# A change to a kernel

A Trainium2 kernel in Tile. Each change is traced through the code before it is run; then its result is given, and at the end why.

## The inputs

From the reference program:

~~~python
kernel_name = 'mk_gnn_preln_d1_gnn_r8_0cdbfd'
_drawn_inputs = setup_inputs
def setup_inputs(seed: int=0):
    np.random.seed(seed)
    _w = jnp.asarray
    def _rec_inputs():
        import jax
        import jax.numpy as jnp
        _gk = jax.random.key(seed)
        x = -0.0008691 + 1 * jax.random.normal(jax.random.fold_in(_gk, 1), (6250, 128), jnp.float32)
        _s = jax.random.randint(jax.random.fold_in(_gk, 2), (100000,), 0, 6250, jnp.int32)
        _d = jax.random.randint(jax.random.fold_in(_gk, 3), (100000,), 0, 6250, jnp.int32)
        _loop = jnp.arange(6250, dtype=jnp.int32)
        src = jnp.concatenate([_s, _d, _loop])
        dst = jnp.concatenate([_d, _s, _loop])
        _o = jnp.argsort(dst, stable=True)
        src = src[_o]
        dst = dst[_o]
        return (x, src, dst)
    x, src, dst = _rec_inputs()
    def _L0_gnn_setup():
        import jax, jax.numpy as jnp
        import numpy as np
        N_NODES = 1250
        N_EDGES = 80000
        IN_CH = 128
        OUT_CH = 128
        key = jax.random.key(seed)
        k1, k2, k3, k4 = jax.random.split(key, 4)
        x = jax.random.normal(k1, (N_NODES, IN_CH), dtype=jnp.float32)
        edge_index = jax.random.randint(k2, (2, N_EDGES), 0, N_NODES, dtype=jnp.int64)
        bound = 1.0 / np.sqrt(2 * IN_CH)
        W = jax.random.uniform(k3, (OUT_CH, 2 * IN_CH), dtype=jnp.float32, minval=-bound, maxval=bound)
        b = jax.random.uniform(k4, (OUT_CH,), dtype=jnp.float32, minval=-bound, maxval=bound)
        return {'x': x, 'W': W, 'b': b, 'edge_index': edge_index}
    _L0_gnn_all = _L0_gnn_setup()
    _L0_gnn_in = {k: v for k, v in _L0_gnn_all.items() if k in ('W', 'b')}
    del _L0_gnn_all
    return {'x': x, 'src': src, 'dst': dst, 'L0_gnn_W': _L0_gnn_in['W'], 'L0_gnn_b': _L0_gnn_in['b']}
def setup_inputs(seed=0):
    import zlib
    import numpy as np
    out = dict(_drawn_inputs(seed))
    spreads = {}
    factors = {}
    for name, (base, spread) in spreads.items():
        noise = np.random.default_rng([zlib.crc32(name.encode()), seed]).standard_normal(out[name].shape)
        drawn = base * np.exp(spread * noise) if base else spread * noise
        out[name] = jnp.asarray(drawn.astype(out[name].dtype))
    for name, factor in factors.items():
        out[name] = (out[name] * factor).astype(out[name].dtype)
    return out
~~~

## The kernel

This version passes the check below. Parts that the changes do not touch are left out, as marked.

~~~python
import math
from contextlib import ExitStack
import concourse.bass as bass
import concourse.tile as tile
from concourse import mybir
from concourse.masks import make_identity
F32 = mybir.dt.float32
F32R = mybir.dt.float32r
BF16 = mybir.dt.bfloat16
F16 = mybir.dt.float16
I32 = mybir.dt.int32
I16 = mybir.dt.int16
AF = mybir.ActivationFunctionType
ALU = mybir.AluOpType
PSUM = bass.MemoryType.PSUM
DRAM = bass.MemoryType.DRAM
P = 128
FMAX = float.fromhex("0x1.fffffep+127")
FMAXR = float.fromhex("0x1.ffep+127")
VMAX = 1.0e30
WMAX = 1.0e30
EPS = 1e-5
MAGIC = 12582912.0
L = 125
LD = 49
WIN = 1792
NBLK = WIN // P
REST = 512
PT = 411
NS = 432
POS = 44
U = 8
GB = 5
TL = 10
PL = TL // 2
SLOTS = 4
MID = 62
ONE = 50
SQ = 64
WN = 14
def divisor_near(n, target, most):
    return min((d for d in range(1, most + 1) if n % d == 0), key=lambda d: abs(d - target))
def gnn_kernel(tc, x, src, dst, W, b, out):
    nc = tc.nc
    N, C = x.shape
    E = src.shape[0]
    Q = N // L
    assert C == P and Q * L == N and Q <= ONE and P * LD >= N and E >= WIN
    SB = divisor_near(E, max(math.isqrt(E), 1 + E // 400), 2048)
    NB = E // SB
    assert NB <= 512
    NG = NS // U
    assert NS % U == 0
    GQ = 10
    LASTD = N - (P - 1) * LD
    PARTS = ((0, 112), (112, L))
    deg = E / N
    near = [min(max(round((P * i + P / 2) / deg - WN / 2), 0), LD - WN) for i in range(NBLK)]
    XD = LD - 3 * P * NBLK * 2 // (4 * C)
    V = nc.vector
    G_ = nc.gpsimd
    A_ = nc.scalar
    T_ = nc.tensor
    def at(ap, offset, pattern):
        return bass.AP(tensor=ap.tensor, offset=ap.offset + offset, ap=pattern)
    def gather(o, table, idx):
        G_.indirect_dma_start(out=o, out_offset=None, in_=table,
                              in_offset=bass.IndirectOffsetOnAxis(ap=idx, axis=0))
    with ExitStack() as ctx:
        const = ctx.enter_context(tc.tile_pool(name="const", bufs=1))
        dram = ctx.enter_context(tc.tile_pool(name="dram", bufs=1, space=DRAM))
        Bt = dram.tile([N + 1, C], F32, name="Bt")
        XA = dram.tile([N, C], F32, name="XA")
        ZC = 257
        NZ = -(-(PT * (P - 1) + NS) // (P * ZC))
        ODD = NZ * P * ZC
        assert ODD >= P * REST
        Lt = dram.tile([2 * ODD, 1], F32, name="Lt")
        Sz = dram.tile([2 * Q - 1, P], F16, name="Sz")
        Sm = dram.tile([2 * Q - 1, P], F16, name="Sm")
        So = dram.tile([2, P], F16, name="So")
        M = dram.tile([P * (NS + 1), C], F32, name="M")
        M_v = M.rearrange("(k p) c -> p k c", p=P)
        bad = const.tile([1, 1], I32, name="bad")
        ident = const.tile([P, P], F32, name="ident")
        wT = const.tile([P, 2 * C], F32, name="wT")
        bb = const.tile([L, C], F32, name="bb")
        eps = const.tile([L, 1], F32, name="eps")
        with ExitStack() as body:
            body.enter_context(tc.manual_schedule())
            keep = body.enter_context(tc.tile_pool(name="keep", bufs=1))
            identb = keep.tile([P, P], BF16, name="identb")
            nid = keep.tile([P, P], F32R, name="nid")
            Bp = keep.tile([L + 1, 2, Q, C], F32R, name="Bp")
            Sel = keep.tile([P, Q, P], F16, name="Sel")
            acc = keep.tile([P, Q * (L + 1)], F32, name="acc")
            IQ = keep.tile([P, Q, NBLK], BF16, name="IQ")
            IW = keep.tile([P, WN, NBLK], BF16, name="IW")
            IL = keep.tile([P, LD, NBLK], BF16, name="IL")
            T3 = keep.tile([P, 3, P, NBLK], BF16, name="T3")
            TQ, TD, TV = (T3[:, i] for i in range(3))
            Vb = [keep.tile([P, 512], F16, name=f"Vb{i}") for i in range(2)]
            Vsq = keep.tile([P, 512], F32, name="Vsq")
            zero = keep.tile([P, 2 * ZC], BF16, name="zero")
            rows = keep.tile([P, GB, U, C], F32, name="rows")
# ... lines 106 to 110 left out
            HX = keep.tile([P, Q * C], F32, name="HX")
            hx16 = HX.bitcast(BF16)
            lists = keep.tile([P, WIN // 2 + REST], F32, name="lists")
            ridx, slim = lists[:, :NS].bitcast(I32), lists[:, NS:2 * NS]
            sdl = lists[:, WIN // 2:]
            badc = keep.tile([P, 24], F32, name="badc")
            ones = keep.tile([P, P], F32, name="ones")
            nbias = keep.tile([P, LD + 1], F32, name="nbias")
            ends = keep.tile([P, LD + 1], F32, name="ends")
            has = keep.tile([P, LD], F32, name="has")
            part = keep.tile([P, LD], F32, name="part")
            S0 = keep.tile([P, 1], F32, name="S0")
            last_e = keep.tile([P, LD], I32, name="last_e")
            lane = keep.tile([P, 1], F32, name="lane")
            shift_c = keep.tile([P, 3], F32, name="shift_c")
# ... lines 126 to 129 left out
            SLOT = (P + 2 * WN) * NBLK
            NLP = P // 2
            def build(u):
                o = (u % SLOTS) * SLOT
                OHQ = hx16[:, o:o + P * NBLK].rearrange("p (q b) -> p q b", b=NBLK)
                o += P * NBLK
                w = WN
                if u == NLP - 1:
                    o, w = SLOTS * SLOT, LD
                OHD = hx16[:, o:o + 2 * w * NBLK].rearrange("p (l w b) -> p l w b", w=w, b=NBLK)
                hots[u] = [OHQ, OHD]
                iw = IW if w == WN else IL
                def over(T, n):
                    return T[:, 2 * u:2 * u + 2].rearrange("p l (o b) -> p l o b", o=1).to_broadcast([P, 2, n, NBLK])
                def cmp_q(a, z):
                    iq = IQ[:, a:z].rearrange("p (o q) b -> p o q b", o=1).to_broadcast([P, 2, z - a, NBLK])
                    oh = at(OHQ, a * NBLK, [list(OHQ.ap[0]), [SQ * NBLK, 2], [NBLK, z - a], [1, NBLK]])
                    V.tensor_tensor(oh, over(TQ, z - a), iq, ALU.is_equal)
                def cmp_d():
                    i = iw.rearrange("p (o w) b -> p o w b", o=1).to_broadcast([P, 2, w, NBLK])
                    V.tensor_tensor(OHD, over(TD, w), i, ALU.is_equal)
                def mul_d():
                    V.tensor_tensor(OHD, OHD, over(TV, w), ALU.mult)
                return [cmp_d, mul_d, lambda: cmp_q(0, 25), lambda: cmp_q(25, Q)]
            def mats(u, b0, b1, ps_v):
                t, lp = divmod(u, PL)
                n = cols[t]
                if lp == 0 and b0 == 0:
                    pvs[t] = ps_v[0].tile([P, 512], F32, name=ps_v[1])
                    T_.matmul(pvs[t][:, :n], zero[:, :P], zero[:, :n], start=True, stop=True)
                OHQ, OHD = hots[u]
# ... lines 161 to 166 left out
            def values(t, a, z):
                z = min(z, cols[t] // (2 * LD))
                pv, v, f = (m[:, :cols[t]].rearrange("q (p l d) -> q l p d", l=2, d=LD) for m in (pvs[t], Vb[t % 2], Vsq))
                for l in range(2):
                    r = slice(SQ * l, SQ * l + Q)
                    A_.activation(f[SQ:SQ + Q, l, a:z], pv[r, l, a:z], AF.Square, bias=shift_c[r, 1:2])
                    A_.activation(v[:Q, l, a:z], pv[r, l, a:z], AF.Identity, bias=shift_c[r, 0:1])
                w = slice(a * 2 * LD, z * 2 * LD)
                A_.activation(Vb[t % 2][SQ:SQ + Q, w], Vsq[SQ:SQ + Q, w], AF.Identity, bias=shift_c[SQ:SQ + Q, 2:3])
            Gt = [None] * NG
            state = {"gathered": 0, "ran": 0, "prev": None}
            def gather_group():
                i = state["gathered"]
                state["gathered"] = i + 1
                G = rows[:, i % GB]
                Gt[i] = G
                for j in range(U):
                    k = i * U + j
                    gather(G[:, j], Bt[:, :], ridx[:, k:k + 1])
            def stream_step():
# ... lines 187 to 191 left out
                G = Gt[i]
# ... lines 193 to 198 left out
            def more_rows(to):
                while True:
                    if state["gathered"] < NG and state["ran"] > (state["gathered"] - GB) * U + U:
                        gather_group()
                        continue
                    if state["ran"] < min(to, NS, state["gathered"] * U):
                        stream_step()
                        continue
                    break
            with ExitStack() as pre:
                pool = pre.enter_context(tc.tile_pool(name="pre", bufs=1))
                ps_d = pre.enter_context(tc.tile_pool(name="ps_d", bufs=1, space=PSUM))
                ps_t = pre.enter_context(tc.tile_pool(name="ps_t", bufs=2, space=PSUM))
                ps_m = pre.enter_context(tc.tile_pool(name="ps_m", bufs=2, space=PSUM))
                dup_ = ps_d.tile([P, 4, 512], F32, name="dup").rearrange("p b n -> p (b n)")
                dup, spare = dup_[:, :WIN], dup_[:, WIN:]
                lasts_i = pool.tile([1, NB], I32, name="lasts_i")
                with nc.allow_non_contiguous_dma(reason="one element of each block"):
                    A_.dma_start(lasts_i, at(dst, SB - 1, [[E, 1], [SB, NB]]))
                w_sb = pool.tile([P, 2 * C], F32, name="w_sb")
                nc.sync.dma_start(w_sb, W)
                nc.sync.dma_start(bb, at(b, 0, [[0, L], [1, C]]))
                bsrc = pool.tile([33, C], F32, name="bsrc")
# ... lines 222 to 227 left out
                def load_x(q0):
                    for p0, p1 in PARTS:
                        nc.sync.dma_start(xs[p0:p1, q0:q0 + GQ], x_l[p0:p1, q0:q0 + GQ])
                def after(e, a, q0):
                    e.tensor_copy(xs[:1, q0, :1], a[:1, :1])
                    if a.shape[0] == P:
                        e.tensor_copy(xs[96:L, q0, :1], a[96:L, :1])
                    load_x(q0)
# ... lines 236 to 241 left out
                thr = pool.tile([P, 1], F32, name="thr")
                KA = pool.tile([P, 64 + WIN], I16, name="KA")
                KB = pool.tile([P, 64 + WIN], I16, name="KB")
                negr = pool.tile([1, C], F32, name="negr")
                odd_i = pool.tile([P, 1], I32, name="odd_i")
                odd = pool.tile([P, 1], F32, name="odd")
                tri = pool.tile([P, P], F32, name="tri")
                rows_ = pool.tile([1, 4, P], F16, name="rows")
                crow = pool.tile([1, 2, P], F32, name="crow")
                shifts = pool.tile([P, 3], F32, name="shifts")
                onesb = pool.tile([P, 1], BF16, name="onesb")
# ... lines 253 to 266 left out
                G_.iota(lane, pattern=[[1, 1]], base=0, channel_multiplier=1, allow_small_or_imprecise_dtypes=True)
                for i, v in enumerate((float(L - MID), L - MID + 0.5, -0.25)):
                    G_.memset(shift_c[:, i:i + 1], v)
                G_.memset(onesb, 1.0)
                G_.iota(IQ, pattern=[[1, Q], [0, NBLK]], base=0, channel_multiplier=0, allow_small_or_imprecise_dtypes=True)
                G_.iota(IL, pattern=[[1, LD], [0, NBLK]], base=1, channel_multiplier=0, allow_small_or_imprecise_dtypes=True)
                V.memset(badc, 0.0)
                V.memset(KA[:, :64], -1.0)
                V.memset(KB[:, :64], -1.0)
                V.tensor_copy(identb, ident)
                nidb = pool.tile([P, P], BF16, name="nidb")
                V.tensor_scalar_mul(nid, ident, -1.0)
                V.tensor_scalar_mul(nidb, ident, -1024.0)
                V.tensor_scalar(odd_i, odd_i, 1, None, op0=ALU.bitwise_and)
                V.tensor_scalar(odd, odd_i, float(ODD), None, op0=ALU.mult)
                lasts_f = eqs[1][:1].bitcast(F32)[:, :NB]
                A_.copy(lasts_f, lasts_i)
                p = ps_m.tile([P, 512], F32, name="pm")
                T_.matmul(p[:, :NB], ones[:1, :], lasts_f, start=True, stop=True)
                junk = eqs[0]
                below = pool.tile([P, 1], F32, name="below")
                below_i = pool.tile([P, 1], I32, name="below_i")
                within = pool.tile([P, 1], F32, name="within")
                begin = pool.tile([P, 1], F32, name="begin")
                begin_i = pool.tile([P, 1], I32, name="begin_i")
                V.tensor_scalar(junk[:, :NB], p[:, :NB], thr, None, op0=ALU.is_lt, op1=ALU.add, accum_out=below)
                V.tensor_scalar_min(below, below, float(NB - 1))
                V.tensor_copy(below_i, below)
                blk = swin[:, :SB]
                gather(blk, dst.rearrange("(b s) -> b s", s=SB), below_i[:, 0:1])
                big = pool.tile([P, WIN], F32, name="big")
                blk_f = big[:, :SB]
                stats = pool.tile([L, Q, 6], F32, name="stats")
                mv = pool.tile([L, Q, 2], F32, name="mv")
                rstd = pool.tile([L, Q], F32, name="rstd")
                nmr = pool.tile([L, Q], F32, name="nmr")
                def moments(q0, q1):
                    for q in range(q0, q1):
                        V.bn_stats(stats[:, q], xs[:, q])
                    for q in range(q0, q1):
                        V.bn_aggr(mv[:, q], stats[:, q])
                def roots(q0, q1):
                    A_.activation(rstd[:, q0:q1], mv[:, q0:q1, 1], AF.Sqrt, bias=eps)
                def scales(q0, q1):
                    r = rstd[:, q0:q1]
                    V.reciprocal(r, r)
                    V.scalar_tensor_tensor(nmr[:, q0:q1], mv[:, q0:q1, 0], -1.0, r, op0=ALU.mult, op1=ALU.mult)
                w12 = pool.tile([P, C], F32, name="w12")
                bsel = pool.tile([P, L], F32R, name="bsel")
                brow = pool.tile([P, 2, C], F32R, name="brow")
                whi = pool.tile([P, 2 * C], F32R, name="whi")
                wlo = pool.tile([P, 2 * C], F32R, name="wlo")
                V.tensor_sub(w12, w_sb[:, :C], w_sb[:, C:])
                p = ps_m.tile([P, 512], F32, name="pm")
# ... lines 321 to 334 left out
                V.tensor_copy(blk_f, blk)
                V.tensor_scalar(junk[:, :SB], blk_f, thr, None, op0=ALU.is_lt, op1=ALU.add, accum_out=within)
                V.scalar_tensor_tensor(begin, below, float(SB), within, op0=ALU.mult, op1=ALU.add)
                V.tensor_scalar_min(begin, begin, float(E - WIN))
                V.tensor_copy(begin_i, begin)
                dwin = pool.tile([P, WIN], I32, name="dwin")
                gather(swin, src.rearrange("(e o) -> e o", o=1), begin_i[:, 0:1])
                gather(dwin, dst.rearrange("(e o) -> e o", o=1), begin_i[:, 0:1])
                scales(0, GQ)
                nthr = pool.tile([P, 1], F32, name="nthr")
# ... lines 345 to 351 left out
                for i in range(NBLK):
                    G_.iota(IW[:, :, i], pattern=[[1, WN]], base=near[i] + 1, channel_multiplier=0,
                            allow_small_or_imprecise_dtypes=True)
                G_.iota(nbias, pattern=[[-2, LD + 1]], base=-1, channel_multiplier=0,
                        allow_small_or_imprecise_dtypes=True)
                G_.memset(none, -FMAX)
                G_.affine_select(out=tri, in_=ones, compare_op=ALU.is_gt, fill=0.0, base=0, pattern=[[1, P]],
                                 channel_multiplier=-1)
                G_.iota(kk, pattern=[[1, REST]], base=1, channel_multiplier=0, allow_small_or_imprecise_dtypes=True)
                for q0 in range(GQ, Q, GQ):
                    after(G_, dwin, q0)
                zf = zero.bitcast(F32)
                for o in (0, ODD):
# ... lines 365 to 382 left out
                NP_ = Q // 2
                steps = [dict() for _ in range(NP_)]
                lhl = [pool.tile([P, 2, 2 * C], F32R, name=f"lhl{i}") for i in range(2)]
                def bo_of(k):
                    g, i = divmod(2 * k, GQ)
                    a = bos[:L, (g % 2) * GQ * C:(g % 2 + 1) * GQ * C].rearrange("l (q c) -> l q c", c=C)
                    return a, a[:, i:i + 2], i
                def slot(i, k):
                    a = (lw, *lhl)[i][:, k % 2]
                    return a.rearrange("l (j c) -> l j c", c=C)
                def ln_scale(k):
                    for j in range(2):
                        q = 2 * k + j
                        A_.activation(slot(0, k)[:L, j], xs[:, q], AF.Relu, scale=rstd[:, q:q + 1], bias=nmr[:, q:q + 1])
                def ln_turn(k):
                    st = steps[k]
                    st["pt"] = ps_t.tile([P, 2, P], F32, name="pt")
                    for j in range(2):
                        T_.matmul(st["pt"][:, j, :L + 1], slot(0, k)[:L + 1, j], ident[:L + 1, :L + 1], start=j == 0,
                                  stop=True, is_transpose=True, skip_group_check=True)
                    A_.copy(slot(1, k)[:, :, :L + 1], st["pt"][:, :, :L + 1])
                def ln_low(k):
                    st = steps[k]
                    T_.matmul(st["pt"][:, :, :L + 1], nid, slot(1, k)[:, :, :L + 1], start=False, stop=True,
                              skip_group_check=True)
                    A_.copy(slot(2, k)[:, :, :L + 1], st["pt"][:, :, :L + 1])
                def ln_mul(k):
                    st = steps[k]
                    st["pm"] = ps_m.tile([P, 2, 2 * C], F32, name="pm")
                    T_.matmul(st["pm"][:L, :, C:], bsel, brow, start=True, stop=True, skip_group_check=True)
                    for j in range(2):
                        hi, lo = (slot(i, k)[:, j, :L] for i in (1, 2))
                        for a, w in ((hi, whi), (hi, wlo), (lo, whi), (lo, wlo)):
                            T_.matmul(st["pm"][:L, j], a, w, start=False, stop=True, skip_group_check=True)
                    bo, b2, i = bo_of(k)
                    A_.copy(Bp[:L, 0, 2 * k:2 * k + 2], st["pm"][:L, :, :C])
                    A_.copy(b2, st["pm"][:L, :, :C])
                    A_.copy(xs[:, 2 * k:2 * k + 2], st["pm"][:L, :, C:])
                    if i + 2 == GQ:
                        q0 = 2 * k + 2 - GQ
                        for p0, p1 in PARTS:
                            nc.sync.dma_start(Bt_l[p0:p1, q0:q0 + GQ], bo[p0:p1])
                            G_.dma_start(XA_l[p0:p1, q0:q0 + GQ], xs[p0:p1, q0:q0 + GQ], accum_op=ALU.add)
                def ln_rest(k):
                    st = steps[k]
                    T_.matmul(st["pm"][:L, :, :C], nid[:L, :L], Bp[:L, 0, 2 * k:2 * k + 2], start=False, stop=True,
                              skip_group_check=True)
                    A_.copy(Bp[:L, 1, 2 * k:2 * k + 2], st["pm"][:L, :, :C])
                ln_steps = NP_ + 4
                state["ln"] = 0
                def ln_to(n):
                    while state["ln"] < min(n, ln_steps):
                        k = state["ln"]
                        state["ln"] = k + 1
                        for f, d in ((ln_rest, 4), (ln_mul, 3), (ln_low, 2), (ln_turn, 1), (ln_scale, 0)):
                            if 0 <= k - d < NP_:
                                f(k - d)
                dlc = pool.tile([P, WIN], BF16, name="dlc")
                selfm = KB[:, :WIN].bitcast(BF16)
                v16 = lists[:, :WIN // 2].bitcast(BF16)
                q16 = pool.tile([P, WIN], BF16, name="q16")
                out_ = TV.rearrange("p s b -> p (s b)")
                V.tensor_scalar(big, swin, (1 - Q) * 0.5, 1.0 / Q, op0=ALU.add, op1=ALU.mult)
                V.tensor_scalar(v16, big, MAGIC, -MAGIC, op0=ALU.add, op1=ALU.add)
                V.scalar_tensor_tensor(q16, v16, float(-Q), swin, op0=ALU.mult, op1=ALU.add)
                V.tensor_scalar(dlc, dwin, nthr, 0.5, op0=ALU.add, op1=ALU.max)
                V.tensor_scalar_min(dlc, dlc, LD + 0.5)
                V.scalar_tensor_tensor(KA[:, 64:], dlc, 128.0, q16, op0=ALU.mult, op1=ALU.add)
                V.tensor_copy(KB[:, 64:], KA[:, 63:63 + WIN])
                ln_to(4)
                A_.activation(out_, dlc, AF.Square, bias=shifts[:, 0:1])
                A_.activation(out_, out_, AF.Relu, bias=shifts[:, 1:2])
                sl16 = sh_.bitcast(BF16)[:, :WIN]
                A_.activation(sl16, swin, AF.Identity, bias=nthr)
                srci = big.bitcast(I32)
                A_.activation(srci, swin, AF.Identity, bias=1.0)
                worth = v16
                A_.activation(worth, v16, AF.Identity, bias=shifts[:, 2:3])
                def turned(s_, t):
                    for b0 in range(0, NBLK, 8):
                        g = min(8, NBLK - b0)
                        pt = ps_t.tile([P, 8, P], BF16, name="ptb", tag="pt")
                        for j in range(g):
                            T_.transpose(pt[:, j], s_[:, (b0 + j) * P:(b0 + j + 1) * P], identb)
                        A_.copy(t[:, :, b0:b0 + g], pt[:, :g].rearrange("p b l -> p l b"))
                def count(m, e, first=False, last=False):
                    for c0 in range(0, WIN, 512):
                        c1 = min(c0 + 512, WIN)
                        T_.matmul(dup[:, c0:c1], m, e[:, c0:c1], start=first, stop=last)
                for s in range(1, POS + 1):
                    e = eqs[s % 3]
                    if s in (12, 24):
                        turned(*((q16, TQ) if s == 12 else (dlc, TD)))
                    if s == POS:
                        V.memset(e[:, :POS], 0.0)
                        V.tensor_tensor(e[:, POS:], dlc[:, POS:], dlc[:, :WIN - POS], ALU.is_equal)
                    else:
                        i1 = KB[:, 65 - s:65 - s + WIN] if s % 2 else KA[:, 64 - s:64 - s + WIN]
                        V.tensor_tensor(e, KA[:, 64:], i1, ALU.is_equal)
                    count(identb, e, first=s == 1)
                    for g, s0 in ((1, 1), (2, 9), (3, 17), (4, 25)):
                        if s == s0:
                            moments(g * GQ, (g + 1) * GQ)
                            roots(g * GQ, (g + 1) * GQ)
                        if s == s0 + 2:
                            scales(g * GQ, (g + 1) * GQ)
                    ln_to(4 + 14 * max(s - 3, 0) // (POS - 6))
                V.tensor_tensor(selfm, dlc, sl16, ALU.is_equal)
                count(nidb, out_)
                count(nidb, selfm, last=True)
                A_.mul(pk, dlc, 8192.0)
                G_.tensor_tensor(pk, pk, srci, ALU.add)
                ln_to(ln_steps - 4)
                res = KA[:, :WIN].bitcast(BF16)
                csum = big
                V.tensor_scalar(res, dup, 0.0, None, op0=ALU.is_gt)
                first = out_
                A_.activation(first, dup, AF.Square)
                A_.activation(first, first, AF.Relu, scale=-1.0, bias=1.0)
                move = dup.bitcast(I32)
                V.tensor_tensor_scan(csum, onesb.to_broadcast([P, WIN]), res, 0.0, op0=ALU.add, op1=ALU.subtract)
                V.scalar_tensor_tensor(sh_, csum, float(1 << 19), res, op0=ALU.mult, op1=ALU.mult)
                nres = pool.tile([P, 1], F32, name="nres")
                ncap = pool.tile([P, 1], F32, name="ncap")
                V.tensor_tensor(pk, pk, sh_, ALU.bitwise_or)
                V.tensor_scalar(nres, csum[:, WIN - 1:WIN], -1.0, float(WIN), op0=ALU.mult, op1=ALU.add)
                V.tensor_scalar_min(ncap, nres, float(REST))
                T_.matmul(spare[:, :1], tri, ncap, start=True, stop=True)
                ln_to(ln_steps)
                where_i = pool.tile([P, 1], I32, name="where_i")
                for i in range(11):
                    s = 1 << i
                    if s >= WIN:
                        break
                    parts = ((0, WIN - s),)
                    if s == 512:
                        parts = ((0, REST), (1024, min(1024 + REST, WIN - s)))
                    elif s == 1024:
                        parts = ((0, REST),)
                    for a, z in parts:
                        V.tensor_scalar(move[:, a:z], pk[:, a + s:z + s], 1 << (19 + i), None, op0=ALU.bitwise_and)
                        V.copy_predicated(pk[:, a:z], move[:, a:z], pk[:, a + s:z + s])
                    if i == 8:
                        V.tensor_scalar_add(S0, spare[:, :1], 0.0)
                        V.tensor_tensor(where_i, S0, odd, ALU.add)
                lv, lf = big[:, :REST], big[:, REST:2 * REST]
                li, ld = sh_[:, :REST], sh_[:, REST:2 * REST]
                V.tensor_scalar(ld, pk[:, :REST], 13, 63, op0=ALU.logical_shift_right, op1=ALU.bitwise_and)
                V.tensor_tensor(lf[:, 1:], ld[:, 1:], ld[:, :REST - 1], ALU.not_equal)
                V.memset(lf[:, :1], 1.0)
                V.tensor_scalar(li, pk[:, :REST], 8191, None, op0=ALU.bitwise_and)
                V.scalar_tensor_tensor(lf, lf, 0.5, li, op0=ALU.subtract, op1=ALU.mult)
                V.scalar_tensor_tensor(lv, kk, nres, lf, op0=ALU.is_le, op1=ALU.mult)
                G_.indirect_dma_start(out=Lt[:, :], out_offset=bass.IndirectOffsetOnAxis(ap=where_i[:, 0:1], axis=0),
                                      in_=lv, in_offset=None)
                pl = [big[:, 2 * REST:2 * REST + NS], KA.bitcast(F32)[:, :NS]]
                for a, o in zip(pl, (0, ODD)):
                    nc.sync.dma_start(a, at(Lt, o, [[PT, P], [1, NS]]))
                val = q16
                V.tensor_tensor(val, first, worth, ALU.mult)
                turned(val, TV)
                V.tensor_scalar(li.bitcast(F32), kk, nres, 63.0, op0=ALU.is_gt, op1=ALU.mult)
                V.tensor_tensor(sdl, ld, li.bitcast(F32), ALU.max)
                V.memset(acc[:, N:], 0.0)
                for v in Vb:
                    G_.memset(v[96:], 0.0)
                    G_.memset(v[32:64], 1.0)
                for i in range(SLOTS):
                    for o in (Q, SQ + Q):
                        V.memset(hx16[:, i * SLOT + o * NBLK:i * SLOT + (o + SQ - Q) * NBLK], 0.0)
                V.tensor_tensor(pl[0], pl[0], pl[1], ALU.add)
                V.tensor_scalar_mul(slim, pl[0], -2.0)
                V.scalar_tensor_tensor(ridx, slim, -1.0, slim, op0=ALU.mult, op1=ALU.max)
                V.tensor_scalar_mul(slim, slim, 1.0e34)
                for _ in range(GB):
# ... lines 558 to 564 left out
                    for f in build(u):
                        f()
                    mats(u, 0, NBLK, (ps_m, "pm"))
                values(0, 3, PL)
                for f in build(PL):
                    f()
                same, junk = KA[:, :WIN].bitcast(BF16), KB[:, :WIN].bitcast(BF16)
                V.tensor_tensor(same[:, 1:], dlc[:, 1:], dlc[:, :WIN - 1], ALU.not_equal)
                V.tensor_tensor(same[:, 1:], same[:, 1:], selfm[:, :WIN - 1], ALU.mult)
                V.tensor_scalar(same[:, :1], dlc[:, WIN - 1:], float(LD), None, op0=ALU.is_le)
                V.tensor_tensor(same[:, :1], same[:, :1], selfm[:, WIN - 1:], ALU.mult)
                A_.activation(same, same, AF.Copy, accum_out=badc[:, 8:9])
                V.scalar_tensor_tensor(junk[:, 1:], dwin[:, 1:], 1.0, dwin[:, :WIN - 1], op0=ALU.mult, op1=ALU.is_lt,
                                       accum_out=badc[:, 0:1])
                V.tensor_scalar(badc[:, 1:2], nres, float(REST), None, op0=ALU.is_gt)
                fin_ = KB.bitcast(F32)[:, :2 * C]
                def bounded(t, n_, m_, c):
                    for v, op, o in ((VMAX, ALU.is_lt, badc[:m_, c:c + 1]), (-VMAX, ALU.is_gt, badc[:m_, c + 1:c + 2])):
                        V.tensor_scalar(fin_[:m_, :n_], t, v, None, op0=op, op1=ALU.add, accum_out=o)
                        V.tensor_scalar(o, o, -1.0, float(n_), op0=ALU.mult, op1=ALU.add)
                nrow = pool.tile([1, P], F32, name="nrow")
                p = ps_m.tile([P, 512], F32, name="pm")
                T_.matmul(p[:1, :P], begin, ident, start=True, stop=True)
                T_.matmul(p[:1, P:2 * P], ncap, ident, start=True, stop=True)
                V.tensor_copy(nrow, p[:1, P:2 * P])
                V.tensor_tensor(nrow[:, :P - 1], nrow[:, :P - 1], nrow[:, 1:], ALU.add)
                V.tensor_scalar(nrow[:, :P - 1], nrow[:, :P - 1], float(REST), None, op0=ALU.is_lt, op1=ALU.add,
                                accum_out=badc[:1, 10:11])
                one_row = KB[:1].bitcast(F32)
                bs = one_row[:, 512:512 + 2 * P - 1]
                V.tensor_copy(bs[:, :P], p[:1, :P])
                V.tensor_tensor(bs[:, P:], bs[:, 1:P], bs[:, :P - 1], ALU.subtract)
                V.tensor_scalar(one_row[:, :P - 1], bs[:, P:], float(WIN), None, op0=ALU.is_ge, op1=ALU.add,
                                accum_out=badc[:1, 3:4])
                V.tensor_scalar(badc[:1, 4:5], bs[:, P - 1:P], float(E - WIN), None, op0=ALU.is_lt)
                V.tensor_scalar(badc[:1, 6:7], bs[:, 0:1], 0.0, None, op0=ALU.is_gt)
                fl = pool.tile([P, 2 * NBLK], F32, name="fl")
                dl_b = dlc.rearrange("p (b s) -> p b s", s=P)
                V.tensor_tensor(fl[:, :NBLK], dl_b[:, :, 0], IW[:, 0], ALU.is_lt)
                V.tensor_scalar_min(fl[:, NBLK:], dl_b[:, :, P - 1], float(LD))
                V.tensor_tensor(fl[:, NBLK:], fl[:, NBLK:], IW[:, WN - 1], ALU.is_gt)
                V.tensor_reduce(badc[:, 9:10], fl, axis=mybir.AxisListType.X, op=ALU.add)
                V.tensor_scalar(fl[:, :1], thr, float((P - 2) * LD), None, op0=ALU.is_lt)
                V.tensor_tensor(badc[:, 9:10], badc[:, 9:10], fl[:, :1], ALU.mult)
                V.tensor_scalar(fl[:, :1], thr, float((P - 1) * LD), None, op0=ALU.is_lt)
                V.tensor_scalar(fl[:, :1], fl[:, :1], float(LD - LASTD), float(LASTD), op0=ALU.mult, op1=ALU.add)
                V.tensor_tensor(badc[:, 8:9], badc[:, 8:9], fl[:, :1], ALU.not_equal)
                bounded(mv[:, :, 1], Q, L, 16)
                bounded(w_sb, 2 * C, P, 18)
                bounded(bb, C, L, 20)
            with ExitStack() as main:
                fin1 = main.enter_context(tc.tile_pool(name="fin1", bufs=1))
                mid = ExitStack()
                mid2 = mid.enter_context(ExitStack())
                ohp = mid2.enter_context(tc.tile_pool(name="ohp", bufs=5))
                two = mid2.enter_context(tc.tile_pool(name="two", bufs=2))
                ps_z = mid2.enter_context(tc.tile_pool(name="ps_z", bufs=3, space=PSUM))
                ps_s = mid2.enter_context(tc.tile_pool(name="ps_s", bufs=2, space=PSUM))
                ps_v = mid2.enter_context(tc.tile_pool(name="ps_v", bufs=1, space=PSUM))
                plan = {}
                def at_pair(t, i, f):
                    plan.setdefault((t, i), []).append(f)
# ... lines 627 to 637 left out
                        def piece(u=u, j=j):
                            if j == 0:
                                plan[u] = build(u)
                            plan[u][j]()
                        at_pair(t, 5 * r + j, piece)
                pairs = [(t, i) for t in range(len(tiles)) for i in range(0, Q, 2)]
                def one_hots(t, i):
                    n = cols[t]
                    both = []
                    for j in range(2):
                        z = ps_z.tile([P, 512], F32, name="z")
                        oh = ohp.tile([L + 1, TL * LD], F32R, name="oh")
                        T_.matmul(z[:, :n], Sel[:, Q - 1 - i - j], Vb[t % 2][:, :n], start=True, stop=True)
                        A_.activation(oh[:, :n], z[:L + 1, :n], AF.Relu)
                        both.append(oh)
                    return both
                def self_edges(q0):
                    pt = ps_z.tile([P, 512], F32, name="z")[:, :2 * (L + 1)].rearrange("c (j l) -> c j l", l=L + 1)
                    for j in range(2):
                        for e in range(2):
                            T_.matmul(pt[:, j], Bp[:L, e, q0 + j], nid[:L, :L + 1], start=e == 0, stop=e == 1)
                    A_.activation(acc[:, :N].rearrange("c (l q) -> c l q", q=Q)[:, :, q0:q0 + 2],
                                  pt[:, :, :L].rearrange("c j l -> c l j"), AF.Copy, scale=-1.0)
                oh = one_hots(*pairs[0])
                acc2 = None
                dump = fin1.tile([P, REST], BF16, name="dump")
                two_ = fin1.tile([P, LD], F32, name="two_")
# ... lines 665 to 669 left out
                xa0 = fin1.tile([P, XD, C], F32, name="xa")
                xa1 = t3f[:, :(LD - XD) * C].rearrange("p (d c) -> p d c", c=C)
                def xa_of(d0, d1):
                    return xa0[:, d0:d1] if d1 <= XD else xa1[:, d0 - XD:d1 - XD]
                def load_xa(d0, d1):
                    for e, d2, d3, p0, p1 in ((nc.sync, d0, min(d1, LASTD), 0, 112), (A_, d0, min(d1, LASTD), 112, P),
                                              (nc.sync, max(d0, LASTD), d1, 0, 112), (A_, max(d0, LASTD), d1, 112, P - 1)):
                        if d2 < d3:
                            e.dma_start(xa_of(d2, d3)[p0:p1],
                                        at(XA, (p0 * LD + d2) * C, [[LD * C, p1 - p0], [1, (d3 - d2) * C]]))
                def steps_until(k):
                    return min(NS, NS * max(k + 1 - wait, 0) // (until - wait))
                for k, (t, i) in enumerate(pairs):
                    n = cols[t]
                    c0 = tiles[t][0] * LD
                    if i == 0:
                        acc2 = two.tile([P, 2, TL * LD], F32, name="acc2")
                    for f in plan.get((t, i // 2), ()):
                        f()
                    nxt = one_hots(*pairs[k + 1]) if k + 1 < len(pairs) else None
                    ps = ps_s.tile([P, 2, 512], F32, name="ps")
                    for j in range(2):
# ... lines 692 to 699 left out
                    elif i == 0:
                        o = acc[:, c0:c0 + n].rearrange("c (o n) -> c o n", o=1).to_broadcast([P, 2, n])
                        V.tensor_tensor(a, ps[:, :, :n], o, ALU.max)
                    else:
                        V.tensor_tensor(a, a, ps[:, :, :n], ALU.max)
                    more_rows(steps_until(k))
                    oh = nxt
                    if k == Q // 2 - 1:
                        V.tensor_tensor(acc[:, c0:c0 + n], acc[:, c0:c0 + n], acc2[:, 0, :n], ALU.max)
                        V.tensor_tensor(acc[:, c0:c0 + n], acc[:, c0:c0 + n], acc2[:, 1, :n], ALU.max)
                    elif i == Q - 2:
                        V.tensor_tensor(acc[:, c0:c0 + n], acc2[:, 0, :n], acc2[:, 1, :n], ALU.max)
                    if i == 0 and t in (len(tiles) // 2, len(tiles) - 1):
                        load_xa(*((0, XD) if t < len(tiles) - 1 else (XD, LD)))
                    if t in (1, 2):
                        c = (t - 1) * (Q // 2) + i // 2
                        A_.activation(dump, sdl, AF.Sign, scale=2.0, bias=nbias[:, c:c + 1], accum_out=ends[:, c:c + 1])
                    if t == 3 and i == 0:
                        V.tensor_scalar(ends, ends, -0.5, 0.5 * REST, op0=ALU.mult, op1=ALU.add)
                        V.tensor_scalar(ends, ends, S0, None, op0=ALU.add)
                        s_, e_ = ends[:, :LD], ends[:, 1:]
                        V.tensor_tensor(has, e_, s_, ALU.is_gt)
                        V.tensor_scalar(part, s_, float(-(PT // 2)), 1.0 / PT, op0=ALU.add, op1=ALU.mult)
                        V.tensor_scalar(part, part, MAGIC, -MAGIC, op0=ALU.add, op1=ALU.add)
                        V.tensor_scalar(part, part, float(P - 1), None, op0=ALU.min)
                        V.scalar_tensor_tensor(e_, part, float(-PT), e_, op0=ALU.mult, op1=ALU.add)
                        V.tensor_tensor(e_, e_, has, ALU.mult)
                        V.tensor_scalar(two_, e_, float(NS), None, op0=ALU.is_gt, op1=ALU.add, accum_out=badc[:, 11:12])
                        V.tensor_scalar(e_, e_, float(NS), None, op0=ALU.min)
                        V.tensor_scalar(part, part, 0.0, lane, op0=ALU.max, op1=ALU.subtract)
                        V.tensor_tensor(part, part, has, ALU.mult)
                        V.tensor_scalar(part, part, lane, None, op0=ALU.add)
                        V.scalar_tensor_tensor(has, e_, float(P), part, op0=ALU.mult, op1=ALU.add)
                        V.tensor_copy(last_e, has)
                    if state["ran"] == NS and len(Rg) == 1:
# ... lines 735 to 741 left out
                fin = mid.enter_context(tc.tile_pool(name="fin", bufs=1))
                ps_f = mid.enter_context(tc.tile_pool(name="ps_f", bufs=4, space=PSUM))
                p = ps_f.tile([P, 4, P], F32, name="pf")
                T_.matmul(p[:1, 0, :24], ones[:, :1], badc, start=True, stop=True)
                bsum = fin.tile([1, 1], F32, name="bsum")
                V.tensor_reduce(bsum, p[:1, 0, :24], axis=mybir.AxisListType.X, op=ALU.add)
                V.tensor_copy(bad, bsum)
                acc_v = acc[:, :P * LD].rearrange("c (p d) -> c d p", d=LD)
                for R, (d0, d1) in zip(Rg, groups):
                    for j0 in range(d0, d1, 4):
                        j1 = min(j0 + 4, d1)
                        p = ps_f.tile([P, 4, P], F32, name="pf")
# ... lines 754 to 767 left out
        EB = divisor_near(E, P, P)
        beyond = nc.values_load(bad[0:1, 0:1], min_val=0, max_val=1 << 24)
        with tc.If(beyond > 0):
            with tc.tile_pool(name="any", bufs=1) as pool, tc.tile_pool(name="any2", bufs=2) as work, \
                    tc.tile_pool(name="ps_a", bufs=2, space=PSUM) as ps_a:
                BT = pool.tile([P, N], F32, name="BT")
                best = pool.tile([P, N], F32, name="best")
                V.memset(best, -FMAX)
                for n in range(Q):
                    t = work.tile([L, C], F32, name="t")
                    nc.sync.dma_start(t, Bt[1 + n * L:1 + (n + 1) * L, :])
                    p = ps_a.tile([P, P], F32, name="pa")
                    T_.transpose(p[:, :L], t, ident[:L, :L])
                    V.tensor_copy(BT[:, n * L:(n + 1) * L], p[:, :L])
                sd = pool.tile([1, 2, EB], I32, name="sd")
# ... lines 783 to 790 left out
                for n in range(Q):
                    R = work.tile([L, C], F32, name="R")
                    a = work.tile([L, C], F32, name="a")
                    xo = work.tile([L, C], F32, name="xo")
                    none = work.tile([L, C], F32, name="none")
                    mask = work.tile([L, C], I32, name="mask")
                    st = work.tile([L, 8], F32, name="st")
                    hT = work.tile([P, P], F32, name="hT")
# ... lines 799 to 804 left out
                    p = ps_a.tile([P, P], F32, name="pa")
                    T_.transpose(p[:, :L], a, ident[:L, :L])
                    A_.activation(hT[:, :L], p[:, :L], AF.Relu)
                    p = ps_a.tile([P, P], F32, name="pa")
                    T_.matmul(p[:L], hT[:, :L], wT[:, C:], start=True, stop=True)
                    V.tensor_tensor(a, p[:L], bb, ALU.add)
                    p = ps_a.tile([P, P], F32, name="pa")
# ... lines 812 to 818 left out
_INS = ["x", "src", "dst", "L0_gnn_W", "L0_gnn_b"]
def kernel(**inputs):
# ... lines 821 to 825 left out
    for name in _INS:
        a = np.ascontiguousarray(inputs[name])
        arrays[f"in_{name}"] = a
        args.append(nc.dram_tensor(f"in_{name}", a.shape, mybir.dt.from_np(a.dtype), kind="ExternalInput").ap())
    args.append(nc.dram_tensor("out_x", inputs["x"].shape, F32, kind="ExternalOutput").ap())
# ... lines 831 to 835 left out
~~~

## The check

Each version is built for the chip and then run in the instruction-level simulator with its race detector on. The run must end, and the outputs must be finite and agree with the reference within bounds. A version can fail by a data race, a semaphore race, a deadlock, NaN or inf, wrong values, a read of memory that it has not written, or a refusal by the build. The simulator fills memory that was never written with NaN and refuses most reads of bytes that still belong to an earlier tile. Tile gives a tile its slot at its first write; tiles of one tag take their slots in the order in which the code first writes them, while other ready work may be reordered; a deadlock over slots is found when the kernel is built. The race detector takes semaphore waits and drains, with what follows from them, as order. Queue order serves between TensorE's matmuls and transposes, except in the row-tile case below; on another engine it does not order a compute instruction's write after an earlier compute instruction's read, whatever the distance. It also counts as data races, when nothing orders them, two engines on one PSUM bank and 32-partition quadrant, reads included; two matmuls from different row tiles of one tiling mode into one bank and quadrant; and two Pool instructions in which different Q7 cores both read or both write the same 16 partitions, the cores being counted from each operand's start partition. A wait on an engine's compute instruction covers its earlier compute instructions. Most reads of SBUF or PSUM bytes last written under another tensor's name are refused, padding included.

## Change 1, to the kernel above

~~~diff
--- before.py
+++ after.py
@@ -438,10 +438,9 @@
                             if 0 <= k - d < NP_:
                                 f(k - d)
                 dlc = pool.tile([P, WIN], BF16, name="dlc")
-                selfm = KB[:, :WIN].bitcast(BF16)
                 v16 = lists[:, :WIN // 2].bitcast(BF16)
                 q16 = pool.tile([P, WIN], BF16, name="q16")
-                out_ = TV.rearrange("p s b -> p (s b)")
+                out_ = selfm = TV.rearrange("p s b -> p (s b)")
                 V.tensor_scalar(big, swin, (1 - Q) * 0.5, 1.0 / Q, op0=ALU.add, op1=ALU.mult)
                 V.tensor_scalar(v16, big, MAGIC, -MAGIC, op0=ALU.add, op1=ALU.add)
                 V.scalar_tensor_tensor(q16, v16, float(-Q), swin, op0=ALU.mult, op1=ALU.add)
@@ -454,8 +453,7 @@
                 A_.activation(out_, out_, AF.Relu, bias=shifts[:, 1:2])
                 sl16 = sh_.bitcast(BF16)[:, :WIN]
                 A_.activation(sl16, swin, AF.Identity, bias=nthr)
-                srci = big.bitcast(I32)
-                A_.activation(srci, swin, AF.Identity, bias=1.0)
+                A_.activation(big, swin, AF.Identity, bias=1.0)
                 worth = v16
                 A_.activation(worth, v16, AF.Identity, bias=shifts[:, 2:3])
                 def turned(s_, t):
@@ -471,35 +469,30 @@
                         T_.matmul(dup[:, c0:c1], m, e[:, c0:c1], start=first, stop=last)
                 for s in range(1, POS + 1):
                     e = eqs[s % 3]
-                    if s in (12, 24):
-                        turned(*((q16, TQ) if s == 12 else (dlc, TD)))
                     if s == POS:
                         V.memset(e[:, :POS], 0.0)
                         V.tensor_tensor(e[:, POS:], dlc[:, POS:], dlc[:, :WIN - POS], ALU.is_equal)
                     else:
                         i1 = KB[:, 65 - s:65 - s + WIN] if s % 2 else KA[:, 64 - s:64 - s + WIN]
                         V.tensor_tensor(e, KA[:, 64:], i1, ALU.is_equal)
-                    count(identb, e, first=s == 1)
+                    count(identb, e, first=s == 1, last=s == POS)
+                    if s == 6:
+                        count(nidb, out_)
+                    if s == 9:
+                        V.tensor_tensor(selfm, dlc, sl16, ALU.is_equal)
+                        count(nidb, selfm)
                     for g, s0 in ((1, 1), (2, 9), (3, 17), (4, 25)):
                         if s == s0:
                             moments(g * GQ, (g + 1) * GQ)
                             roots(g * GQ, (g + 1) * GQ)
                         if s == s0 + 2:
                             scales(g * GQ, (g + 1) * GQ)
-                    ln_to(4 + 14 * max(s - 3, 0) // (POS - 6))
-                V.tensor_tensor(selfm, dlc, sl16, ALU.is_equal)
-                count(nidb, out_)
-                count(nidb, selfm, last=True)
-                A_.mul(pk, dlc, 8192.0)
-                G_.tensor_tensor(pk, pk, srci, ALU.add)
+                    ln_to(4 + 6 * s // POS)
+                V.scalar_tensor_tensor(pk, dlc, 8192.0, big, op0=ALU.mult, op1=ALU.add)
                 ln_to(ln_steps - 4)
                 res = KA[:, :WIN].bitcast(BF16)
                 csum = big
                 V.tensor_scalar(res, dup, 0.0, None, op0=ALU.is_gt)
-                first = out_
-                A_.activation(first, dup, AF.Square)
-                A_.activation(first, first, AF.Relu, scale=-1.0, bias=1.0)
-                move = dup.bitcast(I32)
                 V.tensor_tensor_scan(csum, onesb.to_broadcast([P, WIN]), res, 0.0, op0=ALU.add, op1=ALU.subtract)
                 V.scalar_tensor_tensor(sh_, csum, float(1 << 19), res, op0=ALU.mult, op1=ALU.mult)
                 nres = pool.tile([P, 1], F32, name="nres")
@@ -509,6 +502,8 @@
                 V.tensor_scalar_min(ncap, nres, float(REST))
                 T_.matmul(spare[:, :1], tri, ncap, start=True, stop=True)
                 ln_to(ln_steps)
+                turned(q16, TQ)
+                turned(dlc, TD)
                 where_i = pool.tile([P, 1], I32, name="where_i")
                 for i in range(11):
                     s = 1 << i
@@ -520,8 +515,8 @@
                     elif s == 1024:
                         parts = ((0, REST),)
                     for a, z in parts:
-                        V.tensor_scalar(move[:, a:z], pk[:, a + s:z + s], 1 << (19 + i), None, op0=ALU.bitwise_and)
-                        V.copy_predicated(pk[:, a:z], move[:, a:z], pk[:, a + s:z + s])
+                        V.tensor_scalar(sh_[:, a:z], pk[:, a + s:z + s], 1 << (19 + i), None, op0=ALU.bitwise_and)
+                        V.copy_predicated(pk[:, a:z], sh_[:, a:z], pk[:, a + s:z + s])
                     if i == 8:
                         V.tensor_scalar_add(S0, spare[:, :1], 0.0)
                         V.tensor_tensor(where_i, S0, odd, ALU.add)
@@ -538,8 +533,14 @@
                 pl = [big[:, 2 * REST:2 * REST + NS], KA.bitcast(F32)[:, :NS]]
                 for a, o in zip(pl, (0, ODD)):
                     nc.sync.dma_start(a, at(Lt, o, [[PT, P], [1, NS]]))
+                same = junk = KB[:, :WIN].bitcast(BF16)
+                V.tensor_tensor(same[:, 1:], dlc[:, 1:], dlc[:, :WIN - 1], ALU.not_equal)
+                V.tensor_tensor(same[:, 1:], same[:, 1:], selfm[:, :WIN - 1], ALU.mult)
+                V.tensor_scalar(same[:, :1], dlc[:, WIN - 1:], float(LD), None, op0=ALU.is_le)
+                V.tensor_tensor(same[:, :1], same[:, :1], selfm[:, WIN - 1:], ALU.mult)
+                A_.activation(same, same, AF.Copy, accum_out=badc[:, 8:9])
                 val = q16
-                V.tensor_tensor(val, first, worth, ALU.mult)
+                V.scalar_tensor_tensor(val, dup, 0.0, worth, op0=ALU.is_equal, op1=ALU.mult)
                 turned(val, TV)
                 V.tensor_scalar(li.bitcast(F32), kk, nres, 63.0, op0=ALU.is_gt, op1=ALU.mult)
                 V.tensor_tensor(sdl, ld, li.bitcast(F32), ALU.max)
@@ -568,12 +569,6 @@
                 values(0, 3, PL)
                 for f in build(PL):
                     f()
-                same, junk = KA[:, :WIN].bitcast(BF16), KB[:, :WIN].bitcast(BF16)
-                V.tensor_tensor(same[:, 1:], dlc[:, 1:], dlc[:, :WIN - 1], ALU.not_equal)
-                V.tensor_tensor(same[:, 1:], same[:, 1:], selfm[:, :WIN - 1], ALU.mult)
-                V.tensor_scalar(same[:, :1], dlc[:, WIN - 1:], float(LD), None, op0=ALU.is_le)
-                V.tensor_tensor(same[:, :1], same[:, :1], selfm[:, WIN - 1:], ALU.mult)
-                A_.activation(same, same, AF.Copy, accum_out=badc[:, 8:9])
                 V.scalar_tensor_tensor(junk[:, 1:], dwin[:, 1:], 1.0, dwin[:, :WIN - 1], op0=ALU.mult, op1=ALU.is_lt,
                                        accum_out=badc[:, 0:1])
                 V.tensor_scalar(badc[:, 1:2], nres, float(REST), None, op0=ALU.is_gt)
~~~

### Trace

1. The hunks in order.
 - `selfm` moves from `KB` to `TV`, shared with `out_`.
 - The `srci` int view is dropped and `big` is written as F32.
 - Both `turned` calls leave the loop. `count(nidb, out_)` moves to s=6, and the `selfm` compare and count to s=9. `last` falls on s=POS. `ln_to` is paced at `4 + 6 * s // POS`.
 - `pk` becomes one Vector instruction; `first` and `move` go.
 - `turned(q16, TQ)` and `turned(dlc, TD)` now follow `ln_to(ln_steps)`.
 - The compaction mask goes from `dup` to `sh_`.
 - The `same` block moves ahead of `val` and from `KA` to `KB`. `val` is taken straight from `dup`.

2. Sharing `TV`. The Scalar engine writes `out_` twice before the loop, and TensorE reads it at s=6 in `count(nidb, out_)`. At s=9 Vector writes `selfm` over it, then `count(nidb, selfm)` reads it. Is `out_` needed after that? The old `first = out_` is removed, and no printed line reads `out_` again. The write after TensorE's read crosses engines on one tile's bytes, which Tile orders. The next overwrite of `TV` is `turned(val, TV)`, and all four `same` lines that use `selfm` are issued before it. `TQ` and `TD` are T3 indices 0 and 1, so their copies miss index 2. `selfm` lives long enough.

3. Accumulation in `dup`. WIN=1792 gives chunks 0-512, 512-1024, 1024-1536 and 1536-1792, one bank each. At s=1 `start=True` opens all four. s=2 through 5, s=6 plus `out_`, s=9 plus `selfm`, and a middle trip such as s=20 all add. At s=44 `stop=True` is the final write, since no `count` follows it. The Trainium skill (PSUM) states that only the first matmul clears the bits and later ones add, so the order of the sums is free. Counts reach 44 at most. The diagonal -1024 is exact in bf16, so the sums remain exact.

4. `sl16` is a view of `sh_`, read at s=9 rather than after the loop. It is written by the Scalar engine before the loop from `swin` and `nthr`. The first overwrite of `sh_` is `V.scalar_tensor_tensor(sh_, csum, ...)`, after the loop. Closed by those lines.

5. `ln_to` pacing. Trips: s=1 gives 4, s=8 gives 5, s=22 gives 7, s=44 gives 10. Step k=9 runs `ln_scale(9)`, for q=18 and 19, in group 1. That needs `scales(10, 20)`, issued at s=3. Later groups are scaled by s=27 (25 + 2), before `ln_to(25)`. `moments(g)` reads raw `xs` while `ln_mul` overwrites `xs[:, 2k:2k+2]`. `ln_mul` reaches k=6 at most inside the loop, so q at most 13, and `moments(10, 20)` ran at s=1. No group is overwritten before its statistics.

6. Slots of `pt`. `ln_turn(k)` takes one and `ln_low(k)` finishes with it one step later, so two buffers suffice. The `turned` calls come after `ln_to(ln_steps)`, when every ln step has been issued. Each takes two groups (8 and 6 blocks) of [P, 8, P] BF16, 2 KiB per partition, or one bank. No held slot waits on a later instruction, so no cycle appears. The removed calls leave no wait behind.

7. Are `q16` and `dlc` unchanged at the later transposes? `q16` is next written as `val`, further down. No printed line writes `dlc` after `tensor_scalar_min`. `build` reads TQ and TD only after the compaction. Values are unchanged.

8. The new `pk`: `V.scalar_tensor_tensor(pk, dlc, 8192.0, big, mult, add)`. The old path multiplied on Scalar and added integers on GpSimd. The Trainium skill (VectorE) says that Vector computes in fp32 and is exact below 2^24. The largest term is 49.5*8192 = 405504, plus 6250 is 411754. The low 0.5 gives 4096, also whole. `big` has F32 src+1, written by `A_.activation(big, swin, ...)`. `csum = big` overwrites it only after `pk`. Bits 19 and up stay clear, as 411754 < 524288. The result is exact, and both SBUF inputs start at partition 0.

9. The mask in `sh_`. Its content is folded into `pk` by `bitwise_or` before the shift loop. For i=0, `sh_[:, 0:1791]` is written, then read by `copy_predicated`. A middle trip, i=9 (s=512), uses (0, 512) and (1024, 1280). i=10 uses (0, 512). Each trip writes precisely the range that it reads. Dtype: `li = sh_[:, :REST]` is bitcast to F32 and `sh_` enters a bitwise OR with `pk`, which fits a 4-byte integer tile. `li` and `ld` write `sh_` only after the loop. `sh_` and `pk` are declared in lines left out. The overlap inside `copy_predicated` on `pk` is as before, and the mask and data ranges are now two SBUF inputs both starting at partition 0, so the quadrant hang rule is not met.

10. Does `dup` survive until `val`? `move` formerly overwrote it; now nothing does. `T_.matmul(spare[:, :1], ...)` has `start=True` in the bank that holds columns 1536-1791. Is that data lost? The Trainium skill (PSUM) says that `first_mm` clears bits, not data, and column 1792 alone is written. No later matmul accumulates into `dup`. Vector reads and TensorE writes of that bank fall under Tile's bank dependencies.

11. Equality of `val`. Old: Relu(1 - dup^2), which is 1 for dup=0 and 0 for every other integer. New: `is_equal` 0. An outside entry or self edge sits near -1024 or below, hence 0 in both. One operand is in PSUM, `worth` in SBUF, and the output is bf16 in SBUF, which is legal. `worth` in `lists` is intact, as `slim` and `ridx` are written later.

12. `same` in `KB`. The last loop read of `KB` is at s=43. Columns 1: and :1 are both written before the activation reads all 1792. Its copy is in place, and `badc` was zeroed early; column 8 gets its sum and is adjusted later by `fl`. `KA` meanwhile receives the `pl[1]` DMA, a different tile. `junk` then overwrites `KB` after the Scalar engine has finished, which Tile orders. `bs` and `fin_` write their parts before reading them. The formula for `same` has the same terms as before.

13. Leftover names: `srci`, `first` and `move` have no other printed use. `junk` is redefined earlier; lines 558-564 are left out, and no printed line between uses it.

14. Weighing. No fault follows from the printed lines. The riskiest new access is the late read of `dup` in `val`, after the `spare` matmul restarted its bank; it closes because only bits are cleared and `move` no longer writes there. Second is `selfm` in `TV`, closed by `turned(val, TV)` following the `same` block. The forecast is that the version passes, with residual doubt over the hidden declarations.

Verdict before the run: it passes the check (chance of passing: 86 in 100).

### Result

The version passed the check. It also gave the right result on a Trainium2 chip.

## Why change 1 passed

A near version read memory that it had not written, or went out of bounds:

~~~text
RuntimeError: Attempt to read data for sbuf tensor T3_85 (id: 19) accessed memory that's uninitialized
~~~

From that version to this one:

~~~diff
--- before.py
+++ after.py
@@ -503,4 +503,6 @@
                 T_.matmul(spare[:, :1], tri, ncap, start=True, stop=True)
                 ln_to(ln_steps)
+                turned(q16, TQ)
+                turned(dlc, TD)
                 where_i = pool.tile([P, 1], I32, name="where_i")
                 for i in range(11):
~~~

The easiest place to break was the filling of `TQ` and `TD`, planes 0 and 1 of `T3`. Change 1 removes from the counting loop the only printed lines that filled them before `build` reads them: `turned(*((q16, TQ) if s == 12 else (dlc, TD)))`. Their replacement is the pair `turned(q16, TQ)` and `turned(dlc, TD)` after `ln_to(ln_steps)`.

Each call writes 14 blocks, in groups of 8 and 6, through `A_.copy(t[:, :, b0:b0 + g], ...)`. The readers come later: `build(u)` compares `over(TD, w)` and `over(TQ, z - a)`. The sources still hold the right data: `q16` is overwritten as `val` only afterwards, and no printed line writes `dlc` after its last clamp.

The near version differs only by lacking the two calls, and its run stopped with "sbuf tensor T3_85 ... uninitialized". The message does not name the plane or the reader. Plane 2, `TV`, is written as `out_`, `selfm` and `val`, so the unwritten bytes are in planes 0 and 1. The first reader is likely `cmp_d`, which `build` returns first and which reads `TD`.

The deciding rule is the check's: a Vector compare that reads SBUF never written fails. The message confirms it. Tile orders accesses that exist; it does not supply a missing write.

The trace in hindsight. The forecast was right. Step 2 miscounts one detail: of the four Vector lines of the `same` block only the two multiplications read `selfm`; all of them still come before `turned(val, TV)`, so its conclusion stands. Step 7 decided it: it keeps `q16` and `dlc` unchanged until the later transposes and puts `build` after them. It checked the values but did not say that these two calls are now the only printed writers of planes 0 and 1 before `build` reads them, and step 14 ranked the late read of `dup` and `selfm` in `TV` as the riskiest places instead.

The passes in the simulator and on the chip settle the doubts about the declarations left out for `sh_` and `pk` (steps 8 and 9) and about the values behind step 11's "near -1024 or below", which rests on `shifts`, whose contents are left out; they settle these for the tested inputs only.

To carry over. When a change moves the calls that fill planes of a shared tile out of a loop, check for each plane that a write still stands before its first reader, and that the source of that write has not yet been reused.
